# A change to a kernel

A Trainium2 kernel in raw Bass. Each change is traced through the code before it is run; then its result is given, and at the end why.

## The inputs

From the reference program:

~~~python
kernel_name = 'mk_conv_preact_d2_conv_nchw256_r2_dc9fe8'
~~~

The reference program's inputs, by name, type and shape:

~~~text
x: float32 [2, 128, 128, 128]
L0_conv_Wa: float32 [128, 128]
L0_conv_ba: float32 [128]
L0_conv_Wb: float32 [128, 128]
L0_conv_bb: float32 [128]
L0_conv_Wg: float32 [128, 128]
L0_conv_bg: float32 [128]
L0_conv_Wo: float32 [128, 128]
L0_conv_bo: float32 [128]
L1_conv_w_off: float32 [18, 128, 3, 3]
L1_conv_b_off: float32 [18]
L1_conv_w_def: float32 [128, 128, 3, 3]
~~~

## The kernel

This version passes the check below. Parts that the changes do not touch are left out, as marked.

~~~python
from contextlib import ExitStack
import concourse.bass as bass
from concourse import mybir
IMGS, CH, HH, WW = 2, 128, 128, 128
P = 128
GC = 4
GROUPS = IMGS * CH // GC
GPI = CH // GC
FG = GC * WW
TAPS, NOFF = 9, 18
REACH = 2
MARGIN = REACH + 1
BR, WC, UW = 8, 4, 64
# ... lines 14 to 22 left out
SRC_R, SRC_C = BR + 2 * MARGIN, WC + 2 * REACH
# ... lines 24 to 36 left out
EPS = 1e-5
TINY = 1e-30
# ... lines 39 to 49 left out
RAW_AT = 96
CONST_AT = RAW_AT + NOFF
# ... lines 52 to 54 left out
TROWS = 3
# ... lines 56 to 70 left out
PIXEL_SCALE, WEIGHT_TOP = 128.0, 8192.0
DEF, OFF = 0, 1
def wait(eng, sem, n):
    if isinstance(n, int) and n <= 0:
        return
    eng.wait_ge(sem, n)
# ... lines 77 to 85 left out
def preact_conv_kernel(nc, x, Wa, ba, Wb, bb, Wg, bg, Wo, bo, w_off, b_off, w_def,
                       ident_d, group_mask_d, select_d, select_all_d, coords_d, out):
    with ExitStack() as ctx:
        def sb(name, shape, dt=F32):
            return ctx.enter_context(nc.sbuf_tensor(name, shape, dt))
        def sem(name):
            return ctx.enter_context(nc.semaphore(name))
        x1_pad = nc.dram_tensor("x1_pad", [IMGS, CH, BLOCKS * RB, PADC], F32, kind="Internal").ap()
        hat_y = nc.dram_tensor("hat_y", [AHEAD, TROWS, SRC_R * COPIES, 2, CHUNK], F32,
                               kind="Internal").ap()
        hat_x = nc.dram_tensor("hat_x", [AHEAD, SRC_C, TROWS, 2, CHUNK], F32,
                               kind="Internal").ap()
        pairs = [ctx.enter_context(nc.psum_tensor(f"pair{i}", [P, 2, 512], F32)) for i in range(2)]
        bank = [pairs[0][:, 0], pairs[0][:, 1], pairs[1][:, 0], pairs[1][:, 1]]
        bank += [ctx.enter_context(nc.psum_tensor(f"bank{i}", [P, 512], F32))[:]
                 for i in range(4, 8)]
        XR, BATCH = 8, 4
        ident = sb("ident", [P, P])
        group_mask = sb("group_mask", [P, GPI])
        average = sb("average", [P, P])
# ... lines 106 to 125 left out
        w_top_all, w_scale, unscale = (sb(n, [P, 2]) for n in ("w_top_all", "w_scale", "unscale"))
        select = sb("select", [SUM_ROWS, 2, P], F16)
        BR2 = XR // BATCH
        XA = 6
        weights = sb("weights", [P, 2, 2 * TAPS, CW])
        xg = (weights[:, 1].rearrange("p k c -> p (k c)")[:, 0:XR * FG]
# ... lines 132 to 141 stand in the diff
                                  for n in ("samples_hi", "samples_lo"))
        xT_hi, xT_lo = (samples_lo[:].rearrange("p s k c -> p (s k c)")[:, i * FG:(i + 1) * FG]
                        for i in range(2))
# ... lines 145 to 150 stand in the diff
        hy_far, hx_far = (t.rearrange("p (k c) -> p k c", k=TAPS) for t in (hy_flat, hx_flat))
        x1g = (hy_flat[:, 0:BATCH * GC * PADC]
               .rearrange("p (s f w) -> p s f w", s=BATCH, f=GC))
# ... lines 154 to 156 left out
        mv1 = sb("mv1", [P, BR2, BATCH, 2])
        mv2 = sb("mv2", [P, GROUPS, 2])
        mg2 = sb("mg2", [P, GROUPS, 2])
        devs = sb("devs", [P, GROUPS])
        devs2 = sb("devs2", [P, GROUPS])
        vare2 = sb("vare2", [P, GROUPS])
        picked = sb("picked", [P, 2, IMGS, GPI])
        stats_c = sb("stats_c", [P, 2, IMGS])
        norm_c = sb("norm_c", [P, 2, IMGS])
        norm_band = sb("norm_band", [P, 2, IMGS, BPI])
        raw = sb("raw", [P, RING * RB, PADC])
        far_raw = raw[:, 0:SRC_R, :].rearrange("p r w -> p (r w)")
# ... lines 169 to 182 left out
        chosen = (zT_flat[:, (2 + TAPS) * P:(3 + TAPS) * P].bitcast(BF16)
# ... lines 184 to 194 left out
        bias_row, bias_rest = (y[0:1, 0, i * 2 * P:(i + 1) * 2 * P] for i in range(2))
# ... lines 196 to 212 left out
        in_f32 = sem("in_f32")
        in_off = sem("in_off")
        in_def = sem("in_def")
        const_set = sem("const_set")
        cleared = sem("cleared")
        in_select = sem("in_select")
        in_bias = sem("in_bias")
        bias_set = sem("bias_set")
# ... lines 221 to 223 left out
        rows_copied = sem("rows_copied")
        x_in = [sem(f"x_in{s}") for s in range(XR)]
        x1_out = [sem(f"x1_out{s}") for s in range(BATCH)]
# ... lines 227 to 240 stand in the diff
        xT_ready = sem("xT_ready")
        xT_hi_ready = sem("xT_hi_ready")
        xT_lo_ready = sem("xT_lo_ready")
# ... lines 244 to 284 left out
        scaling = sem("scaling")
# ... lines 286 to 303 left out
        def general(eng, band, per_band, at_start=None, before_image=None, before_band=None):
            eng.wait_ge(flags_ready, 2)
            needed = eng.value_load(any_flag[:], min_val=0, max_val=1)
            with eng.If(needed != 0):
                if at_start:
                    at_start()
                with eng.Fori(0, IMGS) as img:
# ... lines 311 to 326 left out
        def batch_ahead(g, s):
            if s % BATCH != 2:
                return None
            if isinstance(g, int):
                c = g // BATCH + 1
# ... lines 332 to 337 stand in the diff
            v = g + 1 - a
            na = (TGROUPS + 1) // 2
            return n * na + a, n * (TGROUPS - na) + v
# ... lines 341 to 370 left out
        def _(sp):
# ... lines 372 to 379 left out
            for dst, src in ((w_abg[:, 0], Wa), (w_abg[:, 1], Wb), (w_abg[:, 2], Wg), (w_o[:], Wo),
# ... lines 381 to 384 left out
                             (ident[:], ident_d), (group_mask[:], group_mask_d)):
                sp.dma_start(dst, src).then_inc(in_f32, 16)
# ... lines 387 to 390 left out
            sp.dma_start(bias_off[0:NOFF, :],
                         b_off.rearrange("(p a) -> p a", a=1)).then_inc(in_off, 16)
            sp.dma_start(parts[CONE:KROWS, :], coords_d).then_inc(in_off, 16)
# ... lines 394 to 396 left out
            sp.dma_start(ramps[CONST_AT:CONST_AT + 1, :], coords_d[0:1]).then_inc(in_select, 16)
            def load_ramp(row, of, columns, source):
                for h in range(2):
                    sp.dma_start(
                        ramps[row:row + 1, :].rearrange("p (w h r) -> p h w r", h=2, r=HR)
                        [:, h, columns],
                        coords_d[of:of + 1, :].rearrange("p (w h r) -> p w h r", h=2, r=HR)
                        [:, source, h],
                        allow_slow_non_contiguous=True).then_inc(in_select, 16)
            for i in range(BIAS_PARTS):
                sp.dma_start(ramps[BIAS_AT + i:BIAS_AT + i + 1, :],
                             coords_d[0:1]).then_inc(in_select, 16)
            load_ramp(CONST_AT + 1, 1, slice(0, UW), slice(0, UW))
            load_ramp(CONST_AT + 2, 2, slice(0, UW), slice(0, UW))
            for kx in range(1, RAMPS):
# ... lines 412 to 448 stand in the diff
                             .rearrange("g r f w -> (g r) f w"),
                             x1g[:, s % BATCH]).then_inc(x1_out[s % BATCH], 16)
            def group(g, s):
                if isinstance(g, int) and g == 5:
                    sp.wait_ge(select_set, SELECT_STEPS - 2)
                    sp.dma_start(chosen[RAW_AT:RAW_AT + NOFF], chosen[0:NOFF]
                                 ).then_inc(in_select, 16)
                if isinstance(g, int) and g == GROUPS - XR:
                    sp.wait_ge(bias_set, BIAS_STEPS)
# ... lines 458 to 460 left out
                                     ).then_inc(bias_placed, 16)
                if not isinstance(g, int) or g + XR < GROUPS:
# ... lines 463 to 468 stand in the diff
                sp.wait_ge(x1_out[s], 16 * GROUPS // BATCH)
            sp.wait_ge(pad_out, 16 * 3 * IMGS)
            def load_block(block):
                if block >= IMGS * BLOCKS:
# ... lines 473 to 484 left out
            def spread_hats(n):
                sp.wait_ge(*hats_landed(n))
                for i in range(PIECES):
                    h, g = divmod(i, TROWS)
                    wait(sp, weights_ready, PIECES * (n - 1) + i + 1)
                    top = g + h * HR
                    rows, columns = (slice(top * SRC_C, (top + NEAR_R) * SRC_C),
                                     slice(i * CHUNK, (i + 1) * CHUNK))
                    sp.dma_start(
# ... lines 494 to 496 left out
                        .broadcast_to([COPIES * NEAR_R, SRC_C // COPIES, CHUNK])
                    ).then_inc(hat_in[i], 16)
                    sp.dma_start(
                        hx_flat[rows, columns],
                        hat_x[n % AHEAD, :, g, h].rearrange("(b a) c -> b a c", b=1)
                        .broadcast_to([NEAR_R, SRC_C, CHUNK])).then_inc(hat_in[i], 16)
            def store_hats(n):
                sp.wait_ge(hats_ready, n + 1)
                for h in range(2):
                    columns = slice(h * HALF, (h + 1) * HALF)
                    for copy in range(COPIES):
                        sp.dma_start(
                            hat_y[n % AHEAD].rearrange("g (r o) h c -> (g r) o h c", o=COPIES)
                            [:, copy, h].rearrange("a (k c) -> a k c", k=TROWS),
                            hats[0:Y_ROWS, 0, columns]).then_inc(hat_out[n % AHEAD], 16)
                    sp.dma_start(
                        hat_x[n % AHEAD].rearrange("r g h c -> (r g) h c")
                        [:, h].rearrange("a (k c) -> a k c", k=TROWS),
# ... lines 515 to 522 left out
            for n in range(BANDS + 2):
                if n >= 2 and n % SIDES == 1:
                    store_y(n - 2)
                for block in range(IMGS * BLOCKS):
# ... lines 527 to 538 left out
            def far_band_io(img, b, side, n):
                at = MARGIN + side * UW
                sp.dma_start(far_raw, x1_pad[bass.ds(img, 1), :, bass.ds(b * BR, SRC_R), :]
# ... lines 542 to 559 left out
        def _(pe):
            pe.wait_ge(const_set, 2)
            def spread_rows():
                pe.wait_ge(in_f32, 160)
                nc.tensor.matmul(bank[B_B][:, 0:P], ones_row[:], row_b[:], start=True, stop=True)
                nc.tensor.matmul(bank[B_B][:, P:2 * P], ones_row[:], row_o[:], start=True,
# ... lines 566 to 579 stand in the diff
                    pe.wait_ge(x_in[s], 16 * (g // XR + 1))
                else:
                    pe.wait_ge(x_in[s], (g - s) * (16 // XR) + 16)
                for f in range(GC):
                    mm = nc.tensor.transpose(bank[B_T][:, f * P:(f + 1) * P],
                                             xg[:, s, f * WW:(f + 1) * WW], ident[:])
                mm.then_inc(x_turned, 1)
            def gate(g):
                wait(pe, gated_ready, g + 1)
                wait(pe, x1_ready, g)
                for f in range(GC):
                    mm = nc.tensor.matmul(bank[B_O][:, f * P:(f + 1) * P],
# ... lines 592 to 597 stand in the diff
            pe.wait_ge(abg, 2)
            for j in range(3):
                mm = nc.tensor.transpose(bank[B_W][0:1, j * P:(j + 1) * P], abg_most[:, j:j + 1],
                                         ident[:])
# ... lines 602 to 604 left out
            nc.tensor.matmul(bank[B_W][:, 0:3], ones_row[:], abg_top[:], start=True,
                             stop=True).then_inc(abg, 1)
            pe.wait_ge(abg, ABG_STEPS)
            def group(g, s):
                known = isinstance(g, int)
# ... lines 610 to 615 left out
                ahead = batch_ahead(g, s)
                if ahead:
                    mean_sum(*ahead)
                if not known or g + 1 < GROUPS:
# ... lines 620 to 647 left out
                if known and g == 4:
                    pe.wait_ge(scaling, 4)
                    for j in (DEF, OFF):
                        mm = nc.tensor.transpose(bank[B_W][0:1, j * P:(j + 1) * P],
                                                 w_most[:, j:j + 1], ident[:])
                    mm.then_inc(scaling, 1)
                elif known and g == 6:
                    pe.wait_ge(scaling, 6)
                    nc.tensor.matmul(bank[B_W][:, 0:2], ones_row[:], w_top[:], start=True,
                                     stop=True).then_inc(scaling, 1)
            over(pe, XR, XR, GROUPS, XR, group)
            gate(GROUPS - 1)
            pe.wait_ge(mv2_ready, GROUPS)
# ... lines 661 to 720 left out
            def convolve_offsets(left):
                q = 4
                for k in range(TAPS):
                    ky, kx = k // 3, k % 3
# ... lines 725 to 733 left out
            def convolve_offset_parts(n):
                q = 4
                for i in range(3 * TAPS):
# ... lines 737 to 740 left out
                    ky, kx = k // 3, k % 3
# ... lines 742 to 752 left out
            pe.wait_ge(scaling, W_STEPS)
            bands(pe, {"c": conv, "Q": locate, "s": sample, "T": turn_windows, "O": offsets})
            pe.wait_ge(far_step, 1)
            nc.tensor.transpose(bank[B_OFF][0:BANDS, 0:P], farthest[:],
                                ident[:]).then_inc(far_step, 1)
            pe.wait_ge(far_step, 3)
            nc.tensor.transpose(bank[B_OFF][0:1, 0:BANDS], far_band[:],
                                ident[0:BANDS, 0:BANDS]).then_inc(far_step, 1)
            def far_band_products(img, b, side, n):
# ... lines 762 to 766 left out
                with pe.Fori(0, HH) as h:
                    row = n * HH + h
                    pe.wait_ge(g_row_ready, row + 2)
                    nc.tensor.transpose(bank[B_CONV][:, 0:P], row_z,
                                        ident[:]).then_inc(g_row_turned, 1)
# ... lines 772 to 793 left out
        def _(act):
            act.wait_ge(const_set, 3)
            nc.scalar.activation(sigmoid_of[:], minus_half[:, 0:1], ACT.Sigmoid)
            act.wait_ge(in_f32, 160)
            def norm_x(g, s):
                wait(act, x_turned, g + 1)
                if isinstance(g, int):
                    act.wait_ge(nb_ready, g // BATCH + 1)
                else:
                    act.wait_ge(nb_ready, (g - s) // BATCH + s // BATCH + 1)
                wait(act, xT_lo_ready, g)
                nc.scalar.activation(xT[:], bank[B_T], ACT.Identity,
                                     bias=nbias[:, s // BATCH, s % BATCH:s % BATCH + 1],
                                     scale=rstd[:, s // BATCH, s % BATCH:s % BATCH + 1]
                                     ).then_inc(xT_ready, 1)
            def high_x(g):
# ... lines 810 to 821 stand in the diff
                                     scale=abg_unscale[:, 0:1]).then_inc(aT_ready, 1)
                if ahead:
                    high_x(g + 1)
# ... lines 825 to 828 left out
            over(act, XR, XR, GROUPS, XR, group)
            def make_z(n, u, half):
                block = first_block(n)
                first = block % RING * RB
                whole = min(SRC_R, RING * RB - first)
                rows, at = (slice(0, whole), first) if half == 0 else (slice(whole, SRC_R), 0)
                if half == 0:
                    for needed in range(block, block + -(-SRC_R // RB)):
# ... lines 837 to 841 left out
                patches = bass.AP(tensor=first_row.tensor, offset=first_row.offset,
                                  ap=[first_row.ap[0], [WC, WINDOWS],
                                      [PADC, rows.stop - rows.start], [1, SRC_C]])
# ... lines 845 to 848 left out
                if rows.stop == SRC_R:
                    done.then_inc(z_ready, 1)
            def cast_z(n, u, half):
# ... lines 852 to 857 left out
                for needed in range(block, block + -(-(SRC_R - REACH) // RB)):
# ... lines 859 to 907 left out
            act.wait_ge(scaling, W_STEPS)
# ... lines 909 to 912 left out
        def _(dve):
            nc.vector.memset(average[:], 1.0 / P).then_inc(const_set, 1)
            nc.vector.memset(ones_row[:], 1.0).then_inc(const_set, 1)
            nc.vector.memset(minus_half[:], -0.5).then_inc(const_set, 1)
            def row_stats(g, s):
                if isinstance(g, int):
                    dve.wait_ge(x_in[s], 16 * (g // XR + 1))
                else:
                    dve.wait_ge(x_in[s], (g - s) * (16 // XR) + 16)
# ... lines 922 to 949 stand in the diff
                wait(dve, xbo_ready, g + 1)
                r = s % BATCH
                if isinstance(g, int):
# ... lines 953 to 956 left out
                nc.vector.tensor_tensor(
                    h, bank[B_O].rearrange("p (f w) -> p f w", f=GC),
                    x_bo[:, s % 2, :].rearrange("p (f w) -> p f w", f=GC),
                    ALU.add).then_inc(x1_ready, 1)
# ... lines 961 to 970 left out
            def largest_abg():
                dve.wait_ge(in_f32, 160)
                nc.vector.scalar_tensor_tensor(out=w_abg_work[:], in0=w_abg[:], scalar=-1.0,
                                               in1=w_abg[:], op0=ALU.mult,
# ... lines 975 to 978 left out
            def scale_abg():
                dve.wait_ge(abg, 3)
                nc.vector.tensor_reduce(
                    abg_top[:], bank[B_W][0:1, 0:3 * P].rearrange("p (j c) -> p j c", j=3),
                    AX.X, ALU.max).then_inc(abg, 1)
                dve.wait_ge(abg, 5)
                nc.vector.tensor_scalar(abg_top_all[:], bank[B_W][:, 0:3], TINY, None,
                                        ALU.max).then_inc(abg, 1)
                dve.wait_ge(abg, 7)
                nc.vector.tensor_scalar(abg_unscale[:], abg_top_all[:],
                                        1 / (PIXEL_SCALE * WEIGHT_TOP), None, ALU.mult)
                for j in range(3):
                    ins = nc.vector.tensor_scalar(w_abg_work[:, j], w_abg[:, j],
                                                  abg_scale[:, j:j + 1], WEIGHT_TOP, ALU.mult,
                                                  ALU.mult)
# ... lines 994 to 997 left out
                nc.vector.tensor_tensor(w_abg_lo[:], w_abg_work[:], w_abg_hi[:],
                                        ALU.subtract).then_inc(abg, 1)
            def scale_weights(g):
                if g == 2:
                    dve.wait_ge(in_def, 32)
                    dve.wait_ge(in_off, IN_OFF)
                    for j in (DEF, OFF):
                        nc.vector.scalar_tensor_tensor(
                            out=w_work[j], in0=w_flat[j], scalar=-1.0, in1=w_flat[j],
                            op0=ALU.mult, op1=ALU.max).then_inc(scaling, 1)
                elif g == 3:
                    dve.wait_ge(scaling, 2)
                    for j in (DEF, OFF):
                        nc.vector.tensor_reduce(w_most[:, j:j + 1], w_work[j], AX.X,
                                                ALU.max).then_inc(scaling, 1)
                elif g == 4:
                    dve.wait_ge(select_set, 2)
                    for t in range(TROWS):
                        at = t * TROWS * SRC_R
                        nc.vector.tensor_copy(
                            chosen[0:RAW_AT, 0, at:at + TROWS * SRC_R]
                            .rearrange("p (o k) -> p o k", k=TROWS),
                            select_all[0:RAW_AT, :, 0:SRC_R]
                            .rearrange("p (g k d) o -> p g d o k", g=TROWS, d=2)[:, t, 0])
                    nc.vector.tensor_copy(
                        chosen[0:RAW_AT, 1, 0:SRC_C * TAPS].rearrange("p (o k) -> p o k", k=TAPS),
                        select_all[0:RAW_AT, :, 0:SRC_C]
                        .rearrange("p (k d) o -> p d o k", d=2)[:, 1]).then_inc(select_set, 2)
                    for q in range(0, RAW_AT, 32):
                        nc.vector.tensor_copy(chosen[q:q + 32, 1, RAW_AT:RAW_AT + NOFF],
                                              ident[q:q + 32, q:q + NOFF]).then_inc(select_set, 1)
                elif g == 5:
                    dve.wait_ge(scaling, 5)
# ... lines 1031 to 1053 stand in the diff
                    dve.wait_ge(rows_spread, 1)
                    nc.vector.tensor_copy(all_b[:], bank[B_B][:, 0:P])
                    nc.vector.tensor_copy(all_o[:], bank[B_B][:, P:2 * P]
# ... lines 1057 to 1060 left out
            def group(g, s):
                known = isinstance(g, int)
                ahead = not known or g + XA < GROUPS
# ... lines 1064 to 1071 stand in the diff
                    out=bm[:].rearrange("p (f l) -> p f l", f=GC),
                    in0=bank[B_B].rearrange("p (f l) -> p f l", f=GC),
                    scalar=abg_unscale[:, 1:2],
                    in1=all_b[:].rearrange("p (f l) -> p f l", f=1).broadcast_to([P, GC, P]),
                    op0=ALU.mult, op1=ALU.add).then_inc(bm_ready, 1)
                if ahead:
                    row_stats(g + XA, t)
                if batch:
                    variance(*batch)
                if behind:
                    if ahead:
                        dve.wait_ge(bn_done, g + XA + 1)
                    add_x(g - 1, (s - 1) % XR)
                if ahead:
# ... lines 1086 to 1091 stand in the diff
                if behind:
# ... lines 1093 to 1100 stand in the diff
                        keep_x1_means(g - 1, (s - 1) % XR)
                if known:
                    scale_weights(g)
            over(dve, XR, XR, GROUPS, XR, group)
            last = (GROUPS - 1, (GROUPS - 1) % XR)
            add_x(*last)
            dve.wait_ge(bn2_done, GROUPS)
# ... lines 1108 to 1110 left out
            nc.vector.tensor_copy(mg2[:].rearrange("p g k -> p (g k)"),
                                  bank[B_ST][:, 0:2 * GROUPS]).then_inc(final, 1)
            dve.wait_ge(final, 2)
            nc.vector.tensor_tensor(devs[:], mv2[:, :, 0], mg2[:, :, 0],
                                    ALU.subtract).then_inc(final, 1)
            dve.wait_ge(final, 3)
            nc.vector.tensor_tensor(devs2[:], devs[:], devs[:], ALU.mult).then_inc(final, 1)
            dve.wait_ge(final, 5)
            nc.vector.scalar_tensor_tensor(
                out=vare2[:], in0=bank[B_ST][:, 2 * GROUPS:3 * GROUPS], scalar=EPS,
                in1=mg2[:, :, 1], op0=ALU.add, op1=ALU.add).then_inc(final, 1)
            dve.wait_ge(final, 6)
            for j, per_group in enumerate((vare2[:], mg2[:, :, 0])):
                nc.vector.tensor_tensor(
                    picked[:, j], per_group.rearrange("p (b g) -> p b g", b=IMGS),
                    group_mask[:].rearrange("p (b g) -> p b g", b=1)
                    .broadcast_to([P, IMGS, GPI]), ALU.mult).then_inc(final, 1)
            dve.wait_ge(final, 8)
            for j in range(2):
                nc.vector.tensor_reduce(stats_c[:, j, :], picked[:, j], AX.X,
                                        ALU.add).then_inc(final, 1)
            dve.wait_ge(final, 11)
            nc.vector.scalar_tensor_tensor(
                out=norm_c[:, 1, :], in0=stats_c[:, 1, :], scalar=-1.0, in1=norm_c[:, 0, :],
                op0=ALU.mult, op1=ALU.mult).then_inc(final, 1)
            dve.wait_ge(final, 12)
            for j in range(2):
                nc.vector.tensor_scalar(
                    norm_band[:, j],
                    norm_c[:, j, :].rearrange("p (b n) -> p b n", n=1)
                    .broadcast_to([P, IMGS, BPI]), PIXEL_SCALE, None, ALU.mult).then_inc(final, 1)
            dve.wait_ge(pad_out, 16 * 3 * IMGS)
            nc.vector.memset(hx_flat, 0.0).then_inc(hats_cleared, 1)
            for r in range(BATCH):
                dve.wait_ge(x1_out[r], 16 * GROUPS // BATCH)
            nc.vector.memset(hy_flat, 0.0).then_inc(hats_cleared, 1)
            def split_offsets(n, u, _):
                dve.wait_ge(off_far, n + 1)
                wait(dve, off_split, n)
                nc.vector.scalar_tensor_tensor(
                    out=offs_sum[0:SUMS, :], in0=bank[B_OFF][0:SUMS, :],
                    scalar=unscale[0:SUMS, OFF:OFF + 1], in1=offs_far[0:SUMS, :],
                    op0=ALU.mult, op1=ALU.add).then_inc(off_summed, 1)
# ... lines 1154 to 1164 left out
            def copy_samples_lo(n, u, p):
# ... lines 1166 to 1169 left out
                nc.vector.scalar_tensor_tensor(
                    out=samples_lo[:, u, :, c0:c1], in0=sampled_step(n, p),
                    scalar=1.0, in1=samples_hi[:, u, :, c0:c1],
                    op0=ALU.mult, op1=ALU.subtract).then_inc(lows_ready, 1)
            def split_z(n, u, half):
# ... lines 1175 to 1177 left out
                nc.vector.tensor_tensor(z_lo[:], z_near[:], z_hi[:],
                                        ALU.subtract).then_inc(z_lo_ready, 1)
# ... lines 1180 to 1210 left out
            dve.wait_ge(scaling, W_STEPS)
# ... lines 1212 to 1231 left out
            def next_row(img, b):
                dve.wait_ge(band_row_set, img + b + 1)
                nc.vector.tensor_scalar(band_row[:], band_row[:], float(BR), None,
                                        ALU.add).then_inc(band_row_set, 1)
                dve.wait_ge(band_row_set, img + b + 2)
                after_wait(dve)
            def far_band_weights(img, b, side, n):
# ... lines 1239 to 1268 left out
                with dve.Fori(0, HH) as h:
# ... lines 1270 to 1278 left out
                    for k in range(TAPS):
# ... lines 1280 to 1291 left out
                        nc.vector.tensor_tensor(far_weights, far_hats[:, 0, :],
                                                far_hats[:, 1, :],
                                                ALU.mult).then_inc(g_weights_ready, 1)
                        dve.wait_ge(g_sampled, row * TAPS + k + 1)
                        nc.vector.tensor_tensor(samples[:, k, :], bank[B_S[0]],
                                                samples[:, k, :], ALU.add).then_inc(g_added, 1)
# ... lines 1298 to 1301 left out
                nc.vector.tensor_tensor(
# ... lines 1303 to 1305 left out
                    ALU.add).then_inc(g_y_ready, 1)
# ... lines 1307 to 1314 left out
        def _(pool):
# ... lines 1316 to 1318 left out
            nc.gpsimd.memset(chosen, 0.0).then_inc(select_set, 1)
            nc.gpsimd.memset(ramps[:], 0.0).then_inc(select_set, 1)
            nc.gpsimd.memset(pad_rows, BELOW_ALL).then_inc(pad_set, 1)
            nc.gpsimd.memset(farthest[:], 0.0)
            nc.gpsimd.memset(woff[:], 0.0)
            nc.gpsimd.memset(bias_row, 0.0).then_inc(bias_set, 1)
            nc.gpsimd.memset(x1g, BELOW_ALL).then_inc(cleared, 1)
            pool.wait_ge(const_set, 3)
            def inverse_root(c, s):
                pool.wait_ge(vare_ready, c + 1)
                nc.gpsimd.tensor_tensor(rstd[:, s], vare[:, s], minus_half[:, 0:BATCH],
                                        ALU.pow).then_inc(rstd_ready, 1)
            inverse_root(0, 0)
# ... lines 1332 to 1335 left out
            def low_x(g):
                wait(pool, xT_hi_ready, g + 1)
                nc.gpsimd.tensor_tensor(xT_lo[:], xT[:], xT_hi[:],
                                        ALU.subtract).then_inc(xT_lo_ready, 1)
            low_x(0)
            def split_bias(step):
                if step == 0:
                    pool.wait_ge(in_bias, 16)
                    of = bias_row[:, P + RAW_AT:P + CONST_AT]
                    nc.gpsimd.tensor_copy(
                        bias_row[:, 0:Y_ROWS].rearrange("p (g o k) -> p g o k", g=TROWS, k=TROWS),
                        of.rearrange("p (g k d o) -> p g d o k", g=TROWS, k=TROWS, o=1)[:, :, 0]
                        .broadcast_to([1, TROWS, SRC_R, TROWS])).then_inc(bias_set, 1)
                    nc.gpsimd.tensor_copy(
                        bias_row[:, P:P + X_ROWS].rearrange("p (o k) -> p o k", k=TAPS),
                        of.rearrange("p (k d o) -> p d o k", d=2, o=1)[:, 1]
                        .broadcast_to([1, SRC_C, TAPS])).then_inc(bias_set, 1)
                pool.wait_ge(bias_set, step + 3)
                left = bias_row if step < 2 else bias_rest
                if step % 2 == 0:
                    nc.gpsimd.tensor_copy(bias_parts[:, step // 2], left).then_inc(bias_set, 1)
                else:
                    nc.gpsimd.tensor_tensor(bias_rest, left, bias_parts[:, step // 2],
                                            ALU.subtract).then_inc(bias_set, 1)
# ... lines 1360 to 1365 stand in the diff
                    pool.wait_ge(x_in[s], (g - s) * (16 // XR) + 16)
                wait(pool, x1_ready, g - 1)
                nc.gpsimd.tensor_tensor(
                    x_bo[:, s % 2, :].rearrange("p (f w) -> p f w", f=GC),
# ... lines 1370 to 1377 stand in the diff
                if step == 0:
                    pool.wait_ge(scaling, 8)
                    nc.gpsimd.tensor_tensor(w_scale[:], w_top_all[:], minus_one[:, 0:2],
                                            ALU.pow).then_inc(scaling, 1)
                elif step == 1:
                    pool.wait_ge(scaling, 9)
                    for j in (DEF, OFF):
                        nc.gpsimd.tensor_scalar(
                            w_work[j], w_flat[j], w_scale[:, j:j + 1], WEIGHT_TOP,
                            ALU.mult, ALU.mult).then_inc(scaling, 1)
                elif step == 2:
                    pool.wait_ge(scaling, 11)
                    for j in (DEF, OFF):
                        nc.gpsimd.tensor_copy(w_his[j], w_split[j]).then_inc(scaling, 1)
                elif step == 3:
                    pool.wait_ge(scaling, 13)
                    for j in (DEF, OFF):
                        nc.gpsimd.tensor_tensor(w_los[j], w_split[j], w_his[j],
                                                ALU.subtract).then_inc(scaling, 1)
                    nc.gpsimd.tensor_scalar(
                        unscale[:], w_top_all[:], 1 / (PIXEL_SCALE * WEIGHT_TOP), None,
                        ALU.mult).then_inc(scaling, 1)
            over(pool, XR, XR, GROUPS, XR, group)
            pool.wait_ge(final, 10)
            nc.gpsimd.tensor_tensor(norm_c[:, 0, :], stats_c[:, 0, :], minus_half[:, 0:IMGS],
                                    ALU.pow).then_inc(final, 1)
            for kx in range(3):
                for c0, c1 in ((0, kx * HR), (kx * HR + HALF, CW)):
                    if c0 < c1:
                        nc.gpsimd.memset(by_column_tap(weights)[0:WPIX, :, :, kx, c0:c1],
                                         0.0).then_inc(edges_set, 1)
            def weigh(n, u, i):
# ... lines 1410 to 1416 left out
                first = weights[0:WPIX, u, i * TROWS, :]
                to = bass.AP(tensor=first.tensor, offset=first.offset,
                             ap=[first.ap[0], [CW + HR, TROWS], [1, HALF]])
                nc.gpsimd.tensor_tensor(to, hy_all[0:WPIX, i * TROWS:(i + 1) * TROWS, :],
                                        hx_all[0:WPIX, i * TROWS:(i + 1) * TROWS, :],
                                        ALU.mult).then_inc(weights_ready, 1)
            def low_offsets(n, u, _):
# ... lines 1424 to 1429 left out
                nc.gpsimd.tensor_tensor(offs_parts[64:64 + SUMS, :], offs_sum[0:SUMS, :],
                                        offs_parts[0:SUMS, :], ALU.subtract).then_inc(off_split, 1)
# ... lines 1432 to 1474 left out
~~~

## The check

Each version is built for the chip and then run in the instruction-level simulator with its race detector on. The run must end, and the outputs must be finite and agree with the reference within bounds. A version can fail by a data race, a semaphore race, a deadlock, NaN or inf, wrong values, a read of memory that it has not written, or a refusal by the build. The simulator fills memory that was never written with NaN and refuses most reads of bytes that still belong to an earlier tile.

## Change 1, to the kernel above

~~~diff
--- before.py
+++ after.py
@@ -132,10 +132,8 @@
               .rearrange("p (s c) -> p s c", s=XR))
         st6 = sb("st6", [P, XR, 6])
         mv = sb("mv", [P, BR2, BATCH, 2])
-        mg = sb("mg", [P, BR2, BATCH, 2])
-        spread = sb("spread", [P, BR2, BATCH])
-        dev, dev2, vare, rstd, nbias = (sb(n, [P, BR2, BATCH])
-                                        for n in ("dev", "dev2", "vare", "rstd", "nbias"))
+        dev2, vare, rstd, nbias = (sb(n, [P, BR2, BATCH])
+                                   for n in ("dev2", "vare", "rstd", "nbias"))
         z = sb("z", [P, 2, WINDOWS, SRC_R, SRC_C])
         ramps = z[:, 0].rearrange("p w r c -> p (w r c)")[:, 0:BW // 2].bitcast(BF16)
         samples_hi, samples_lo = (sb(n, [P, 2, 2 * TAPS, CW], F16)
@@ -145,6 +143,7 @@
         unused = samples_hi[:].rearrange("p s k c -> p (s k c)")[:, 0:16 * FG].bitcast(F32)
         x_bo = unused[:, 0:2 * FG].rearrange("p (s c) -> p s c", s=2)
         w_abg_work = unused[:, 7 * FG:7 * FG + 3 * P].rearrange("p (j c) -> p j c", j=3)
+        centring = unused[:, 7 * FG + 3 * P:8 * FG]
         xT, aT, gT, bm, gated = (unused[:, i * FG:(i + 1) * FG] for i in range(2, 7))
         hy_all, hx_all = (sb(n, [P, 2 * TAPS, HALF]) for n in ("hy_all", "hx_all"))
         hy_flat, hx_flat = (t[:].rearrange("p k c -> p (k c)") for t in (hy_all, hx_all))
@@ -227,14 +226,12 @@
         pad_set = sem("pad_set")
         pad_out = sem("pad_out")
         bn_done = sem("bn_done")
+        centring_set = sem("centring_set")
         mv_ready = sem("mv_ready")
         mean_summed = sem("mean_summed")
-        mg_ready = sem("mg_ready")
-        dev_ready = sem("dev_ready")
         dev2_ready = sem("dev2_ready")
         var_summed = sem("var_summed")
         vare_ready = sem("vare_ready")
-        spread_ready = sem("spread_ready")
         rstd_ready = sem("rstd_ready")
         nb_ready = sem("nb_ready")
         x_turned = sem("x_turned")
@@ -332,6 +329,9 @@
                 return (c, c % BR2) if c < GROUPS // BATCH else None
             return ((g - s) // BATCH + s // BATCH + 1, (s // BATCH + 1) % BR2)
         B_T, B_A, B_B, B_G, B_AB, B_O, B_ST, B_W = range(8)
+        sums = bank[B_ST][:, 0:2 * BATCH].rearrange("p (g k) -> p g k", k=2)
+        means, variances = sums[:, :, 0], sums[:, :, 1]
+        devs_of = bank[B_ST][:, 2 * BATCH:3 * BATCH]
         B_OFF, B_CONV, B_ZT, B_S = 0, 2, 3, (4, 5, 6, 7)
         def zT_copied(n, g):
             a = sum(1 for h in range(g + 1) if h % 2 == 0)
@@ -412,37 +412,49 @@
                 load_ramp(CONST_AT + 2 + kx, 2, slice(0, UW - kx), slice(kx, UW))
                 load_ramp(CONST_AT + 2 + kx, 2, slice(UW - kx, UW), slice(UW % WC, UW % WC + kx))
             own = (select_d.rearrange("p (g k) (c r) -> p g c r k", g=TROWS, r=SRC_R))
-            sp.dma_start(chosen[CONST_AT + 1:CONST_AT + 2, 0, 0:SRC_R * TAPS],
-                         coords_d[0:1, 0:SRC_R * TAPS]).then_inc(in_select, 16)
-            for g in range(TROWS):
+            across = chosen[:, 1, 0:SRC_C * TAPS].rearrange("p (c k) -> p c k", k=TROWS)
+            def load_own(g):
                 at = g * TROWS * SRC_R
                 sp.dma_start(
                     chosen[CONST_AT:CONST_AT + 1, 0, at:at + TROWS * SRC_R]
                     .rearrange("p (o k) -> p o k", k=TROWS),
                     own[OWN:OWN + 1, g, 0:1].rearrange("p c r k -> p (c r) k"),
                     allow_slow_non_contiguous=True).then_inc(in_select, 16)
-            across = chosen[:, 1, 0:SRC_C * TAPS].rearrange("p (c k) -> p c k", k=TROWS)
-            for kx in range(TROWS):
+            def load_across(kx):
                 row = CONST_AT + 2 + kx
                 sp.dma_start(across[row:row + 1, :, kx:kx + 1],
                              coords_d[0:1, 0:SRC_C * TROWS].rearrange("p (c k) -> p c k", k=1),
                              allow_slow_non_contiguous=True).then_inc(in_select, 16)
-            for k in range(TAPS):
+            def load_tap(k):
                 sp.dma_start(
                     chosen[CONST_AT:CONST_AT + 1, 1, 0:SRC_C * TAPS]
                     .rearrange("p (c k) -> p c k", k=TAPS)[:, :, k:k + 1],
                     own[AXIS_ROWS + OWN:AXIS_ROWS + OWN + 1, 0, :, 0, 0:1],
                     allow_slow_non_contiguous=True).then_inc(in_select, 16)
-            sp.wait_ge(bias_set, 1)
-            sp.dma_start(bias_row[:, P + RAW_AT:P + CONST_AT],
-                         b_off.rearrange("(p a) -> p a", p=1)).then_inc(in_bias, 16)
-            sp.wait_ge(pad_set, 1)
-            for b in range(IMGS):
+            def load_bias():
+                sp.wait_ge(bias_set, 1)
+                sp.dma_start(bias_row[:, P + RAW_AT:P + CONST_AT],
+                             b_off.rearrange("(p a) -> p a", p=1)).then_inc(in_bias, 16)
+            def pad_image(b):
+                sp.wait_ge(pad_set, 1)
                 for r in (0, PADR - MARGIN):
                     sp.dma_start(x1_pad[b, :, r:r + MARGIN, :].rearrange("c r w -> c (r w)"),
                                  pad_rows).then_inc(pad_out, 16)
                 sp.dma_start(x1_pad[b, :, PADR:, :].rearrange("c r w -> c (r w)"),
                              pad_rows[:, 0:(BLOCKS * RB - PADR) * PADC]).then_inc(pad_out, 16)
+            def constants(g):
+                if g == 0:
+                    load_bias()
+                    sp.dma_start(chosen[CONST_AT + 1:CONST_AT + 2, 0, 0:SRC_R * TAPS],
+                                 coords_d[0:1, 0:SRC_R * TAPS]).then_inc(in_select, 16)
+                if g < TROWS:
+                    load_own(g)
+                    load_across(g)
+                    for k in range(g * TROWS, (g + 1) * TROWS):
+                        load_tap(k)
+                for b in range(IMGS):
+                    if g == TROWS + b:
+                        pad_image(b)
             def store_x1(g, s):
                 wait(sp, x1_ready, g + 1)
                 sp.dma_start(x1_groups[bass.ds(g, 1), MARGIN:MARGIN + HH]
@@ -463,6 +475,8 @@
                     load_x(g + XR, s)
                 if not isinstance(g, int) or g > 0:
                     store_x1(g - 1, (s - 1) % XR)
+                if isinstance(g, int):
+                    constants(g)
             over(sp, XR, XR, GROUPS, XR, group)
             store_x1(GROUPS - 1, (GROUPS - 1) % XR)
             for s in range(BATCH):
@@ -566,14 +580,14 @@
                                  stop=True).then_inc(rows_spread, 1)
             def mean_sum(c, s):
                 wait(pe, mv_ready, BATCH * (c + 1))
-                wait(pe, vare_ready, c)
-                nc.tensor.matmul(bank[B_ST][:, 0:2 * BATCH], average[:],
-                                 mv[:, s].rearrange("p g k -> p (g k)"), start=True,
+                wait(pe, nb_ready, c)
+                nc.tensor.matmul(devs_of, centring, mv[:, s, :, 0], start=True,
                                  stop=True).then_inc(mean_summed, 1)
+                nc.tensor.matmul(sums, average[:], mv[:, s], start=True, stop=False)
             def var_sum(c, s):
                 wait(pe, dev2_ready, c + 1)
-                nc.tensor.matmul(bank[B_ST][:, 2 * BATCH:3 * BATCH], average[:], dev2[:, s],
-                                 start=True, stop=True).then_inc(var_summed, 1)
+                nc.tensor.matmul(variances, average[:], dev2[:, s], start=False,
+                                 stop=True).then_inc(var_summed, 1)
             def turn(g, s):
                 wait(pe, xT_ready, g)
                 if isinstance(g, int):
@@ -592,6 +606,7 @@
                                           gated[:, f * P:(f + 1) * P], w_o[:],
                                           start=True, stop=True)
                 mm.then_inc(o_done, 1)
+            pe.wait_ge(centring_set, 1)
             mean_sum(0, 0)
             var_sum(0, 0)
             spread_rows()
@@ -810,12 +825,18 @@
                 wait(act, xT_ready, g + 1)
                 wait(act, g_done, g)
                 nc.scalar.copy(xT_hi[:], xT[:]).then_inc(xT_hi_ready, 1)
+            def square_deviations(c, s):
+                act.wait_ge(mean_summed, c + 1)
+                nc.scalar.activation(dev2[:, s], devs_of, ACT.Square).then_inc(dev2_ready, 1)
+            square_deviations(0, 0)
             norm_x(0, 0)
             high_x(0)
             def group(g, s):
                 ahead = not isinstance(g, int) or g + 1 < GROUPS
                 if ahead:
                     norm_x(g + 1, (s + 1) % XR)
+                if batch_ahead(g, s):
+                    square_deviations(*batch_ahead(g, s))
                 act.wait_ge(a_done, g + 1)
                 wait(act, ab_done, g)
                 nc.scalar.activation(aT[:], bank[B_A], ACT.Identity, bias=bias_a[:],
@@ -922,28 +943,14 @@
                 nc.vector.bn_stats(st6[:, s, :], xg[:, s, :]).then_inc(bn_done, 1)
             def row_means(g, s):
                 nc.vector.bn_aggr(mv[:, s // BATCH, s % BATCH, :], st6[:, s, :]).then_inc(mv_ready, 1)
-            def deviations(c, s):
-                dve.wait_ge(mean_summed, c + 1)
-                nc.vector.tensor_copy(mg[:, s].rearrange("p g k -> p (g k)"),
-                                      bank[B_ST][:, 0:2 * BATCH]).then_inc(mg_ready, 1)
-                dve.wait_ge(mg_ready, c + 1)
-                nc.vector.tensor_tensor(dev[:, s], mv[:, s, :, 0], mg[:, s, :, 0],
-                                        ALU.subtract).then_inc(dev_ready, 1)
-                dve.wait_ge(dev_ready, c + 1)
-                nc.vector.tensor_tensor(dev2[:, s], dev[:, s], dev[:, s],
-                                        ALU.mult).then_inc(dev2_ready, 1)
             def variance(c, s):
                 dve.wait_ge(var_summed, c + 1)
-                nc.vector.scalar_tensor_tensor(
-                    out=spread[:, s], in0=bank[B_ST][:, 2 * BATCH:3 * BATCH], scalar=EPS,
-                    in1=mg[:, s, :, 1], op0=ALU.add, op1=ALU.add).then_inc(spread_ready, 1)
-                dve.wait_ge(spread_ready, c + 1)
-                nc.vector.tensor_scalar(vare[:, s], spread[:, s], PIXEL_SCALE ** -2, None,
+                nc.vector.tensor_scalar(vare[:, s], variances, EPS, PIXEL_SCALE ** -2, ALU.add,
                                         ALU.mult).then_inc(vare_ready, 1)
             def norm_bias(c, s):
                 dve.wait_ge(rstd_ready, c + 1)
                 nc.vector.scalar_tensor_tensor(
-                    out=nbias[:, s], in0=mg[:, s, :, 0], scalar=-1.0,
+                    out=nbias[:, s], in0=means, scalar=-1.0,
                     in1=rstd[:, s], op0=ALU.mult, op1=ALU.mult).then_inc(nb_ready, 1)
             def add_x(g, s):
                 dve.wait_ge(o_done, g + 1)
@@ -1031,23 +1038,28 @@
                     nc.vector.tensor_reduce(
                         w_top[:], bank[B_W][0:1, 0:2 * P].rearrange("p (j c) -> p j c", j=2),
                         AX.X, ALU.max).then_inc(scaling, 1)
-                elif g == 6:
+                elif g == 7:
+                    dve.wait_ge(scaling, 7)
+                    nc.vector.tensor_scalar(w_top_all[:], bank[B_W][:, 0:2], TINY, None,
+                                            ALU.max).then_inc(scaling, 1)
+                elif g == GROUPS - 4:
                     dve.wait_ge(in_select, IN_SELECT + 16)
                     nc.vector.tensor_copy(select[0:BIAS_AT], chosen[0:BIAS_AT])
                     nc.vector.memset(offs_parts[:], 0.0).then_inc(select_set, 1)
-                elif g == 7:
+                elif g == GROUPS - 3:
                     dve.wait_ge(select_set, SELECT_STEPS - 1)
                     nc.vector.tensor_copy(offs_parts[RAW_AT:SUM_ROWS, :],
                                           ramps[RAW_AT:SUM_ROWS, :]).then_inc(select_set, 1)
-                    dve.wait_ge(scaling, 7)
-                    nc.vector.tensor_scalar(w_top_all[:], bank[B_W][:, 0:2], TINY, None,
-                                            ALU.max).then_inc(scaling, 1)
             for g in range(XA):
                 row_stats(g, g)
                 dve.wait_ge(bn_done, g + 1)
                 row_means(g, g)
+                if g == 0:
+                    dve.wait_ge(in_f32, 160)
+                    dve.wait_ge(const_set, 1)
+                    nc.vector.tensor_tensor(centring, ident[:], average[:],
+                                            ALU.subtract).then_inc(centring_set, 1)
                 if g == BATCH - 1:
-                    deviations(0, 0)
                     variance(0, 0)
                     largest_abg()
                     norm_bias(0, 0)
@@ -1064,8 +1076,6 @@
                 t = (s + XA) % XR
                 behind = not known or g > 0
                 batch = batch_ahead(g, s)
-                if batch:
-                    deviations(*batch)
                 dve.wait_ge(b_done, g + 1)
                 wait(dve, ab_done, g)
                 nc.vector.scalar_tensor_tensor(
@@ -1086,6 +1096,8 @@
                     if not behind:
                         dve.wait_ge(bn_done, g + XA + 1)
                     row_means(g + XA, t)
+                if batch:
+                    norm_bias(*batch)
                 dve.wait_ge(ab_done, g + 1)
                 dve.wait_ge(gT_ready, g + 1)
                 wait(dve, o_done, g)
@@ -1093,8 +1105,6 @@
                     dve.wait_ge(bn2_done, g)
                 nc.vector.tensor_tensor(gated[:], bank[B_AB], gT[:],
                                         ALU.mult).then_inc(gated_ready, 1)
-                if batch:
-                    norm_bias(*batch)
                 if behind:
                     x1_means(g - 1, (s - 1) % XR)
                     if s % BATCH == 0:
@@ -1360,6 +1370,8 @@
             def group(g, s):
                 if not isinstance(g, int) or g + 1 < GROUPS:
                     low_x(g + 1)
+                if batch_ahead(g, s):
+                    inverse_root(*batch_ahead(g, s))
                 if isinstance(g, int):
                     pool.wait_ge(x_in[s], 16 * (g // XR + 1))
                 else:
@@ -1370,8 +1382,6 @@
                     xg[:, s, :].rearrange("p (f w) -> p f w", f=GC),
                     all_o[:].rearrange("p (f l) -> p f l", f=1).broadcast_to([P, GC, P]),
                     ALU.add).then_inc(xbo_ready, 1)
-                if batch_ahead(g, s):
-                    inverse_root(*batch_ahead(g, s))
                 if isinstance(g, int) and XR - BIAS_SPLITS <= g < XR:
                     split_bias(g - (XR - BIAS_SPLITS))
                 step = g - (GROUPS - XR) if isinstance(g, int) else None
~~~

### Trace

1. The hunks, in order.
- Allocation: `mg`, `spread`, `dev` go; `centring` is a new view of `unused` (bytes of `samples_hi`).
- Semaphores: `centring_set` added; `mg_ready`, `dev_ready`, `spread_ready` removed.
- PSUM views on `bank[B_ST]`: `sums` (columns 0:8), `means`, `variances`, `devs_of` (columns 8:12).
- SP: constant, bias and pad loads move into `constants(g)`, called from `group`.
- PE: `mean_sum` issues two matmuls and waits on `nb_ready` instead of `vare_ready`; `var_sum` accumulates with `start=False`; new wait on `centring_set`.
- ACT: new `square_deviations` reads `devs_of`, writes `dev2`.
- DVE: `deviations` removed; `variance` and `norm_bias` read `bank[B_ST]`; select steps move to g = 60, 61; `centring` written at g = 0; `norm_bias` moves earlier in `group`.
- Pool: `inverse_root` moves ahead of the `x_bo` add.

2. Does `centring` overlap anything? FG = 512. `unused` is 16·512 fp16 = 4096 fp32 = 8·FG. `w_abg_work` holds 3584:3968, `centring` 3968:4096, 128 columns, disjoint from `xT` to `gated` (1024:3584). DVE writes it after `in_f32 >= 160` (covers `ident`) and `const_set >= 1`; the first increment of `const_set` among the printed lines is the `average` memset. PE reads it behind `pe.wait_ge(centring_set, 1)`. The view is in bounds and written before use.

3. Is the arithmetic the same? `ident - average` is symmetric, so `centring.T @ mv[:, s, :, 0]` is row mean minus group mean, the old `dev`. `variances` gets the averaged row variance, then the averaged `dev2`, then `(x + EPS) * PIXEL_SCALE ** -2`, as before. `devs_of` has `start=True`, then `sums` has `start=True`. The Trainium skill, "PSUM — Partial Sum Buffer", states that such a matmul clears the written-bits of the bank, not its data, and that a write sets the bits of its own columns. So columns 8:12 keep their data, columns 0:8 have bits set, and `var_sum` adds onto columns 1, 3, 5, 7. This holds provided no `start=True` matmul lands in `bank[B_ST]` in between; the placement of `var_sum` in PE's `group` is left out.

4. The accesses to `bank[B_ST]` for batch c = 0, in code order:
- PE: `nc.tensor.matmul(devs_of, centring, mv[:, s, :, 0], start=True, stop=True).then_inc(mean_summed, 1)`
- PE: `nc.tensor.matmul(sums, average[:], mv[:, s], start=True, stop=False)`, with no increment
- ACT: `act.wait_ge(mean_summed, c + 1)`, then `nc.scalar.activation(dev2[:, s], devs_of, ACT.Square)`

Is the ACT read of columns 8:12 kept apart from the PE write of columns 0:8? `mean_summed` reaches 1 when the first matmul completes. The second matmul has no wait before it and carries no semaphore. ACT waits only on `mean_summed`. PE's next wait, `dev2_ready`, comes after the `sums` matmul. So the ACT read and the `sums` write may both be in flight, on one bank and all four quadrants. The same page warns that two engines on one bank and quadrant collide even at disjoint columns, and that guards go by bank, not by address. In the old code the only matmul of `mean_sum` carried the increment, so no PE write was open when the reader started. This is an unordered bank conflict, at c = 0 in the prologue.

5. The remaining pairs on that bank. `var_sum` waits on `dev2_ready >= c + 1`, so it follows the ACT read. `variance` waits on `var_summed`; matmuls complete in program order, so `sums` has landed too. `norm_bias` reads `means` after `rstd_ready >= c + 1`, which follows `vare_ready`, which follows `variance`. The next `mean_sum(c + 1)` waits on `nb_ready >= c + 1`, the increment of that last read. Those pairs are closed by semaphores. In the prologue, `spread_rows` writes `bank[B_B]`, a different bank.

6. Reuse of `dev2[:, s]` and `mv`. ACT writes slot c % 2 after `mean_summed >= c + 1`, which needs `nb_ready >= c`, downstream of `var_summed` for c − 1 and so of c − 2. For `mv[:, s]`, the `sums` matmul read has no increment of its own, but DVE passes `var_summed >= c + 1` in `variance` before `row_means` refills that slot: batch 0 passes it in the prologue, and slot 0 is refilled at g = 2 (group 8). Batch 1 passes it at g = 2, refilled at g = 6. Ordered.

7. Is there a cycle at g = 2, c = 1? PE `mean_sum(1, 1)` needs `mv_ready >= 8`: six from the prologue, two from groups 0 and 1; `nb_ready >= 1` from the prologue. ACT runs `norm_x(3)`, needing `x_turned >= 4`, then the square. PE's printed order puts `mean_sum` before the `g + 1 < GROUPS` block, and `mean_sum` needs nothing from ACT's group 2. DVE `variance(1)` needs `var_sum(1)`, and `norm_bias(1)` now stands before `gated`, so `var_sum` must not sit behind a wait on `gated_ready >= 3`. PE lines 620 to 647 are left out, so this is not settled; `variance` already stood before `gated` in the old order, so the printed move adds only `rstd_ready`. Pool gives it after `low_x(3)`, which needs `xT_hi_ready >= 4` from `high_x(3)`, after `a_done >= 3` and `g_done >= 3`. No printed line makes those wait on DVE's `gated` of g = 2. Pool's `x_bo` add for g = 2 follows `variance(1)`, while `add_x(1)` needs only `xbo_ready >= 2`. No cycle shows.

8. The SP moves. `constants` runs for integer g: 0 to 2 give 1 + 3·(1 + 1 + 3) = 16 `in_select` loads, the same as the old 1 + 3 + 3 + 9. Pads go at g = 3 and 4, 6 DMAs, 96 = `16 * 3 * IMGS`. All precede the g = 5 copy, so `IN_SELECT + 16` is still the full count. `load_bias` keeps `bias_set >= 1`, `pad_image` keeps `pad_set >= 1`. Pool's `split_bias` waits on `in_bias >= 16`, issued at SP's g = 0. The wait that orders these loads after the `chosen` memset stands in left-out lines 394 to 396 or nearby and is not judged.

9. The select steps. g = 60 and 61 lie in the last XR groups, which other code treats as integers (`g == GROUPS - XR`). `select_set` counts are unchanged: SP waits for `SELECT_STEPS - 2`, reached at g = 4; the last two increments come later in the same order. `scaling >= 7` stays at g = 7. Whether `offs_parts` aliases a buffer live at g = 60 is in left-out lines.

10. Legality. ACT may read PSUM; `variance` and `norm_bias` each take one PSUM input; `dev2` is in SBUF for the matmul; fp32 strided views are element aligned. SBUF use shrinks.

11. Weighing. Values, counts and waits hold on the printed lines, and no deadlock shows. The one open fault is step 4: ACT reads `bank[B_ST]` released by the first matmul while the following `sums` matmul writes the same bank with nothing ordering them. It is met in the prologue, before any unsettled point of steps 7 to 9. The forecast is a PSUM bank conflict reported as a data race; a pass remains possible if the detector compares only bytes.

Verdict before the run: it fails with a data race (chance of passing: 35 in 100).

### Result

The version failed with a data race.

~~~text
PsumBankConflict: PSUM bank conflict (core 0): Activation READ(bank6) and the earlier PE WRITE(bank6) both use PSUM bank 6, partitions 0-31, and nothing orders them: the earlier instruction is PE instruction #2 and engine Activation is only synchronized with PE instructions through #1.
Prior Instruction I-2417 :  PE Matmult out=[dt.float32@bank6_set:[[512, 128], [1, 8]]] in=[dt.float32@mv_set:[[16, 128], [1, 8]], dt.float32@average_set:[[128, 128], [1, 128]]] start_tensor_calc=True stop_tensor_calc=False tile_size=(128, 128) tile_position=(0, 0) 
Current Instruction I-11815 : ACT Activation wait:S[mean_summed]>=1 out=[dt.float32@dev2_set:[[8, 128], [1, 4]]] in=[dt.float32@bank6_set+8:[[512, 128], [1, 4]], 0, 1, 0] func=ActivationFunctionType.Square  update:S[dev2_ready]++1
~~~

## Trying a fix

Step 4 found it. PE instruction #2, the eight-column `sums` write at bank 6, follows #1, the `devs_of` matmul that raises `mean_summed`; the Activation read at offset 8 is synchronized only through #1. The increment has to sit on #2, which completes after #1.

~~~diff
--- before.py
+++ after.py
@@ -583,6 +583,7 @@
                 wait(pe, nb_ready, c)
                 nc.tensor.matmul(devs_of, centring, mv[:, s, :, 0], start=True,
-                                 stop=True).then_inc(mean_summed, 1)
-                nc.tensor.matmul(sums, average[:], mv[:, s], start=True, stop=False)
+                                 stop=True)
+                nc.tensor.matmul(sums, average[:], mv[:, s], start=True,
+                                 stop=False).then_inc(mean_summed, 1)
             def var_sum(c, s):
                 wait(pe, dev2_ready, c + 1)
~~~

With the increment on the `sums` matmul, ACT starts only after both writes to bank 6, and `mean_summed` still counts one per batch. `var_sum` waits on `dev2_ready`, so no PE write is open during the read. Remaining risks are the read of `devs_of` after `sums` cleared its written-bits, though not its data, and the left-out lines of steps 7 to 9. A pass is likely. Chance of passing: 76 in 100.

The patched version passed the check.

The run confirms the cure: `mean_summed` now follows both writes, and the forecast's worry about reading `devs_of` after its written-bits were cleared did not come true; the patched version was not run on a chip. Given up is only the overlap of the square with the `sums` matmul, which was the fault. The increment did not have to sit on #2: issuing the `sums` matmul in `var_sum`, behind `dev2_ready`, should also order the pair, but that was not run.

## Why change 1 failed

The deciding rule is in the Trainium skill, "PSUM — Partial Sum Buffer": semaphores must guard PSUM by bank and quadrant, not by address. Before the change, the single matmul of `mean_sum` carried the increment. On a chip, by that page, an overlap raises `PSUM_COLLISION` (status 1004) and can give the reader wrong data; whether these two short accesses overlap depends on timing, and this was not run.

The trace in hindsight. Step 4 decided it: it named the exact pair, at c = 0.

The first result settles the doubt in step 11: the detector compares banks, not only bytes. Steps 3, 7, 8 and 9 rested in part on left-out lines: the place of `var_sum` in PE's `group`, the wait that orders the `chosen` loads after the memset, and aliasing of `offs_parts`. The patched version moves nothing but the increment, so in the simulator those places gave no deadlock, race or output out of bounds. The trace named no second fault, and the passing run showed none.

To carry over. When a change puts several matmuls into one PSUM bank and quadrant beside a ScalarE or VectorE access, check that each matmul is ordered against that access: for example before it, with the awaited increment on that matmul, a later one or a later drain, or after it, behind a wait for its completion. This holds even where the columns are disjoint.
